# A change to a kernel

A Trainium2 kernel in raw Bass. Each change is traced through the code before it is run; then its result is given, and at the end why.

## The inputs

The reference program's inputs, by name, type and shape:

~~~text
x: float32 [32, 32, 512]
itok_Bx16_0_63: int32 [32, 16]
itok_B_207_1644: int32 [32]
itok_B_0_15: int32 [32]
condB_scale: float32 [32]
itok_Bx4096x4096_0_255: int32 [32, 512, 512]
condB_wscale: float32 [32]
itok_Bx4096_0_255: int32 [32, 512]
condB_bscale: float32 [32]
itok_B_3_7: int32 [32]
_lenS: int32 [32]
L0_cond_Wq: float32 [4096, 512]
L0_cond_Wk: float32 [1024, 512]
L0_cond_Wv: float32 [1024, 512]
L0_cond_Wo: float32 [512, 4096]
L0_cond_q_norm_w: float32 [128]
L0_cond_k_norm_w: float32 [128]
L0_cond_k_cache: float32 [64, 32, 8, 128]
L0_cond_v_cache: float32 [64, 32, 8, 128]
L1_cond_weights: float32 [16, 32, 32]
L2_cond_weight: float32 [512, 512]
L2_cond_bias: float32 [512]
L3_cond_A: float32 [8, 512, 16]
L3_cond_B: float32 [8, 16, 512]
~~~

## The kernel

This version passes the check below. Parts that the changes do not touch are left out, as marked.

~~~python
import numpy as np
import concourse.bass as bass
from concourse import mybir
from contextlib import ExitStack
F32 = mybir.dt.float32
I32 = mybir.dt.int32
BF16 = mybir.dt.bfloat16
ALU = mybir.AluOpType
ACT = mybir.ActivationFunctionType
AX = mybir.AxisListType
B, S, HID = 32, 32, 512
D, HQ, HK = 128, 32, 8
REP = HQ // HK
PAGES, PSIZE, NPP = 64, 32, 16
L = NPP * PSIZE
KEYS = L + S
P = 128
KC = HID // P
BT = P // S
TILES = B // BT
GH = 2
GROUPS = HK // GH
QH = GH * REP
ROUNDS = GROUPS * TILES
PAIRS = BT * GH
HALF = PAIRS // 2
CH = L // P
PCOLS = (CH + 1) * P
QKV = (QH + 2 * GH) * D
NORMED = QH + GH
CONDS, NAD, RANK = 16, 8, 16
SCALE = 1.0 / float(np.sqrt(D))
EPS = 1e-6
MASKED = -1e30
TWO_PI = 2.0 * np.pi
# ... lines 36 to 41 stand in the diff
    key_pos = np.concatenate([np.arange(L), np.full(S, -2.0 ** 31)]).astype(np.float32)
    inv_freq = (1.0 / np.float32(10000.0) ** (np.arange(0, D, 2, dtype=np.float32) / np.float32(D))).astype(np.float32)
    lane = np.arange(P)
    cols = np.zeros((P, 8), np.float32)
    cols[:, 0] = lane % S
    cols[:, 1] = lane // RANK
    cols[:, 2] = -0.5
    return {
        "c_ident": np.eye(P, dtype=np.float32),
        "c_key_pos": np.broadcast_to(key_pos, (P, KEYS)).copy(),
# ... lines 52 to 54 left out
def build(nc, t):
    ctx = ExitStack()
    with ctx:
        def sb(name, shape, dt=F32):
            return ctx.enter_context(nc.sbuf_tensor(name + "_sb", shape, dt))
        def sem(name):
            return ctx.enter_context(nc.semaphore(name))
        ident = sb("ident", [P, P])
        key_pos = sb("key_pos", [P, KEYS])
        cols = sb("cols", [P, 8])
        acc = sb("acc", [P, TILES, HID])
        wqkv = sb("wqkv", [P, KC, QKV])
        wo = sb("wo", [P, QH, HID])
        xT = sb("xT", [P, KC, P])
        qraw = sb("qraw", [P, NORMED, D])
        rope_a = sb("rope_a", [P, NORMED, D])
        rope_b = sb("rope_b", [P, NORMED, D])
# ... lines 72 to 80 left out
        kv = sb("kv", [P, BT, CH, 2 * GH * D])
# ... lines 82 to 89 left out
        oT = sb("oT", [P, QH, BT, S])
        page_rows = sb("page_rows", [P, GROUPS, B * CH], I32)
        rows_now = sb("rows_now", [P, BT, CH], I32)
        lens = sb("lens", [P, B])
        mask = sb("mask", [P, BT, KEYS], BF16)
        rope_c = sb("rope_c", [P, TILES, 2, D])
        rope_s = sb("rope_s", [P, TILES, 2, D])
        wT = sb("wT", [P, KC, HID])
        wq_in = sb("wq_in", [P, KC * HID], I32)
        dscale = sb("dscale", [P, B])
        small = sb("small", [P, 8, B])
        bias_row = sb("bias_row", [P, HID])
        psum = ctx.enter_context(nc.psum_tensor("psum", [P, 8 * 512], F32))
# ... lines 103 to 158 stand in the diff
                sp.wait_ge(s["v_sb"], m + 1)
                sp.sem_inc(s["sync_waits"], 1)
                sp.wait_ge(s["pv_done"], m * PAIRS)
# ... lines 162 to 181 stand in the diff
            sp.dma_start(aid_i[:], t["aid_rep"]).then_inc(s["tabs_in"], 16)
# ... lines 183 to 198 stand in the diff
                po.sem_inc(s["pool_waits"], 1)
                po.tensor_scalar(varr[:], ssq[:], 1.0 / D, EPS, ALU.mult, ALU.add).then_inc(s["var_done"], 1)
# ... lines 201 to 215 stand in the diff
                    po.sem_inc(s["pool_waits"], 1)
                    for c in range(CH):
# ... lines 218 to 228 stand in the diff
            cos_t = qrope[:, 4:8, :].rearrange("p h d -> p (h d)")
            act.wait_ge(s["angles"], 1)
            nc.scalar.activation(sin_t, sin_t, ACT.Sin)
            nc.scalar.activation(cos_t, cos_t, ACT.Sin).then_inc(s["achain"], 1)
            def take_proj(m, first=False):
# ... lines 234 to 241 stand in the diff
                nc.scalar.copy(qraw[:, QH:NORMED, :].rearrange("p h d -> p (h d)"), bank(MA, GH * D)).then_inc(s["raw_a"], 1)
                if not first:
                    act.wait_ge(s["vnew_in"], m * (16 * BT))
                nc.scalar.copy(v_nat[:], psum[:, 512 * MA + GH * D:512 * (MA + 1)]).then_inc(s["v_sb"], 1)
            def squares(m):
# ... lines 247 to 249 left out
                for h in range(NORMED):
                    ins = nc.scalar.activation(squared[:, h, :], qraw[:, h, :], ACT.Square, accum_out=ssq[:, h:h + 1])
                ins.then_inc(s["ssq_done"], 1)
            def take_queries(n):
                act.wait_ge(s["qt_psum"], 2 * n + 1)
                nc.scalar.copy(qT[:, 0].rearrange("p b (j s) -> p j b s", j=REP),
                               bank(MA).rearrange("p (j b s) -> p j b s", j=REP, b=BT)).then_inc(s["qt_sb_a"], 1)
                act.wait_ge(s["kn_psum"], n + 1)
                nc.scalar.copy(kT_new[:].rearrange("p h k -> p (h k)"), bank(MA, GH * P)).then_inc(s["kn_sb"], 1)
            def keys(n, i):
                act.wait_ge(s["kt_psum"], n * PAIRS + (i + 1))
                nc.scalar.copy(kT[:, i % 2, :], bank(KT)).then_inc(s["kt_sb"], 1)
# ... lines 262 to 266 left out
            def round_(n, last):
                for i in range(PAIRS + 2):
                    if i + 1 < PAIRS:
                        keys(n, i + 1)
                    if i < PAIRS:
                        act.wait_ge(s["s_done"], n * PAIRS + (i + 1))
# ... lines 273 to 283 stand in the diff
                if not last:
                    take_queries(n + 1)
                    keys(n + 1, 0)
                take_outputs(n, 1)
            def take_outputs(n, half):
                act.wait_ge(s["ot_psum"], 2 * n + (half + 1))
                nb = BT // 2
                nc.scalar.copy(oT[:, :, nb * half:nb * (half + 1), :].rearrange("p h b s -> p b h s"),
                               bank(MB).rearrange("p (b h s) -> p b h s", b=nb, h=QH)).then_inc(s["ot_sb"], 1)
# ... lines 293 to 303 stand in the diff
            def chained(ins):
# ... lines 305 to 318 stand in the diff
            HD = D // 2
            ang = rope_b[:, 0:4, :].rearrange("p h d -> p (h d)")
            turns = rope_b[:, 4:8, :].rearrange("p h d -> p (h d)")
            for i in range(TILES):
                chained(nc.vector.tensor_scalar(ang[:, HD * i:HD * (i + 1)], rope_a[:, 0, 0:HD], small[:, 6, i:i + 1], None, ALU.mult))
            for quarter, dst in ((0.0, qrope[:, 0:4, :]), (0.25, qrope[:, 4:8, :])):
                r = dst.rearrange("p h d -> p (h d)")
                chained(nc.vector.tensor_scalar(turns, ang, 1.0 / TWO_PI, quarter, ALU.mult, ALU.add))
                chained(nc.vector.tensor_scalar(turns, turns, ROUNDER, None, ALU.add))
                chained(nc.vector.tensor_scalar(turns, turns, -ROUNDER, None, ALU.add))
# ... lines 329 to 333 left out
                ins = nc.vector.tensor_scalar(r, r, PI_F, -PI_F, ALU.min, ALU.max)
                if not quarter:
                    chained(ins)
            ins.then_inc(s["angles"], 1)
            v.wait_ge(s["achain"], 1)
            sin_t = qrope[:, 0:4, :].rearrange("p h d -> p (h d)").rearrange("p (t d) -> p t d", t=TILES)
            cos_t = qrope[:, 4:8, :].rearrange("p h d -> p (h d)").rearrange("p (t d) -> p t d", t=TILES)
            for kind in range(2):
                w1 = rope_a[:, 1 + kind, 0:HD].unsqueeze(1).to_broadcast([P, TILES, HD])
                w2 = rope_a[:, 1 + kind, HD:D].unsqueeze(1).to_broadcast([P, TILES, HD])
                chained(nc.vector.tensor_tensor(rope_c[:, :, kind, 0:HD], cos_t, w1, ALU.mult))
# ... lines 345 to 360 stand in the diff
                    v.wait_ge(s["roped"], m)
                nc.vector.tensor_copy(qraw[:, REP:QH, :].rearrange("p h d -> p (h d)"), bank(MB)).then_inc(s["raw_v"], 1)
            def rotate(m, tile):
                v.wait_ge(s["raw_a"], 2 * m + 2)
                v.wait_ge(s["raw_v"], m + 1)
                v.wait_ge(s["ab_done"], m)
                for kind, lo, hi in ((0, 0, QH), (1, QH, NORMED)):
                    n_h = hi - lo
                    c = rope_c[:, tile, kind, :].rearrange("p a d -> p (a d)").unsqueeze(1).to_broadcast([P, n_h, D])
                    nc.vector.tensor_tensor(rope_a[:, lo:hi, :], qraw[:, lo:hi, :], c, ALU.mult)
                    for half in range(2):
                        other = 1 - half
                        sn = rope_s[:, tile, kind, HD * half:HD * (half + 1)].rearrange("p a d -> p (a d)").unsqueeze(1).to_broadcast([P, n_h, HD])
                        ins = nc.vector.tensor_tensor(rope_b[:, lo:hi, HD * half:HD * (half + 1)],
                                                      qraw[:, lo:hi, HD * other:HD * (other + 1)], sn, ALU.mult)
                ins.then_inc(s["roped"], 1)
            def add_halves(m):
                v.wait_ge(s["roped"], m + 1)
                nc.vector.tensor_tensor(rope_a[:], rope_a[:], rope_b[:], ALU.add).then_inc(s["rope_add"], 1)
            def normalise(m):
# ... lines 381 to 383 left out
                nc.vector.tensor_tensor(qrope[:], rope_a[:], rstd[:].unsqueeze(2).to_broadcast([P, NORMED, D]),
                                        ALU.mult).then_inc(s["ab_done"], 1)
            def take_queries(n):
                v.wait_ge(s["qt_psum"], 2 * n + 2)
                nc.vector.tensor_copy(qT[:, 1].rearrange("p b (j s) -> p j b s", j=REP),
                                      bank(MB).rearrange("p (j b s) -> p j b s", j=REP, b=BT)).then_inc(s["qt_sb_v"], 1)
# ... lines 390 to 402 stand in the diff
                            v.wait_ge(s["mask_done"], n * BT + (i // GH + 1))
                        if i >= 2:
                            v.wait_ge(s["p_sb"], n * PAIRS + (i - 1))
                        else:
                            v.wait_ge(s["p_sb"], n * PAIRS)
                        v.wait_ge(s["s_psum"], n * PAIRS + (i + 1))
                        v.sem_inc(s["vector_waits"], 1)
                        nc.vector.tensor_tensor_reduce(out=sc[:, i % 2, :], in0=psum[:, 512 * SC:512 * SC + KEYS],
                                                       in1=mask[:, i // GH, :], scale=-SCALE, scalar=3e38,
                                                       op0=ALU.add, op1=ALU.min,
                                                       accum_out=bias[:, i % 2:i % 2 + 1]).then_inc(s["s_done"], 1)
                    if 1 <= i <= PAIRS:
                        j = i - 1
                        if j >= 2:
                            v.wait_ge(s["pv_done"], n * PAIRS + (j - 1))
                        else:
                            v.wait_ge(s["pv_done"], n * PAIRS)
                        v.wait_ge(s["pt_psum"], n * PAIRS + (j + 1))
                        nc.vector.tensor_copy(pT[:, j % 2, :], psum[:, 512 * PT:512 * PT + PCOLS]).then_inc(s["pt_sb"], 1)
                    if not last and i >= 2 and i % GH == 0:
# ... lines 423 to 449 stand in the diff
                v.wait_ge(s["rows_v"], 2 * n + (half + 1))
                v.wait_ge(s["pv_done"], n * PAIRS + HALF * (half + 1))
# ... lines 452 to 503 stand in the diff
                    ins = mm(bank(MB if part == 1 else MA), xT[:, k, :], wqkv[:, k, 512 * part:512 * (part + 1)],
                             start=(k == 0), stop=(k == KC - 1))
                ins.then_inc(s["proj_psum"], 1)
            def keys(n, i):
                b, h = divmod(i, GH)
                if h == 0:
                    pe.wait_ge(s[f"kv_in{b}"], (n + 1) * (16 * CH))
                pe.wait_ge(s["kt_sb"], n * PAIRS + i)
                for c in range(CH):
                    ins = nc.tensor.transpose(bank(KT)[:, P * c:P * (c + 1)], kv[:, b, c, D * h:D * (h + 1)], ident[:])
                ins.then_inc(s["kt_psum"], 1)
            def queries(n, first=False):
                pe.wait_ge(s["ab_done"], n + 1)
                pe.wait_ge(s["v_sb"], n + 1)
                for j in range(REP):
                    ins = nc.tensor.transpose(bank(MA)[:, P * j:P * (j + 1)], qrope[:, j, :], ident[:])
                ins.then_inc(s["qt_psum"], 1)
                if not first:
                    pe.wait_ge(s["ot_sb"], 2 * n - 1)
                for j in range(REP):
                    ins = nc.tensor.transpose(bank(MB)[:, P * j:P * (j + 1)], qrope[:, REP + j, :], ident[:])
                ins.then_inc(s["qt_psum"], 1)
                pe.wait_ge(s["qt_sb_a"], n + 1)
# ... lines 527 to 538 stand in the diff
                    if i < PAIRS:
                        b, h = divmod(i, GH)
                        if i == 0:
                            pe.wait_ge(s["kn_sb"], n + 1)
                            pe.wait_ge(s["qt_sb_v"], n + 1)
                        pe.wait_ge(s["kt_sb"], n * PAIRS + (i + 1))
                        pe.wait_ge(s["s_done"], n * PAIRS + i)
                        mm(bank(SC), qT[:, h, b, :], kT[:, i % 2, :], start=True, stop=True)
                        mm(bank(SC + 1, S), qT[:, h, b, :], kT_new[:, h, S * b:S * (b + 1)],
                           start=True, stop=True).then_inc(s["s_psum"], 1)
                    if 1 <= i <= PAIRS:
                        j = i - 1
                        pe.wait_ge(s["p_sb"], n * PAIRS + (j + 1))
                        pe.wait_ge(s["pt_sb"], n * PAIRS + j)
                        for c in range(CH + 1):
                            ins = nc.tensor.transpose(psum[:, 512 * PT + P * c:512 * PT + P * (c + 1)],
                                                      probs[:, j % 2, P * c:P * (c + 1)], ident[:])
                        ins.then_inc(s["pt_psum"], 1)
                    if i >= 2:
                        j = i - 2
                        b, h = divmod(j, GH)
                        if j == 0:
                            pe.wait_ge(s["vnew_in"], (n + 1) * (16 * BT))
                        if j % HALF == 0:
                            pe.wait_ge(s["o_sb"], 2 * n + j // HALF)
                        pe.wait_ge(s["pt_sb"], n * PAIRS + (j + 1))
                        for c in range(CH + 1):
                            vals = kv[:, b, c, D * (GH + h):D * (GH + h + 1)] if c < CH else v_new[:, b, D * h:D * (h + 1)]
                            ins = mm(bank(O)[:, D * (j % HALF):D * (j % HALF + 1)], pT[:, j % 2, P * c:P * (c + 1)], vals,
                                     start=(c == 0), stop=(c == CH))
# ... lines 569 to 576 stand in the diff
                        outputs(n, 0)
                if not last:
# ... lines 579 to 589 stand in the diff
                if half and not last:
                    pe.wait_ge(s["qt_sb_v"], n + 2)
                elif half:
                    pe.wait_ge(s["ot_sb"], 2 * n + 1)
# ... lines 594 to 628 stand in the diff
           L2_cond_bias, L3_cond_A, L3_cond_B):
    import concourse.bacc as bacc
    from concourse.bass_utils import run_bass_kernel_spmd
    def rep(a, n=P):
        return np.broadcast_to(np.asarray(a).reshape(1, -1), (n, np.asarray(a).size))
    def by_row(a):
        a = np.asarray(a).reshape(TILES, BT, 1, -1)
        return np.broadcast_to(a, (TILES, BT, S, a.shape[-1])).reshape(TILES, P, -1).transpose(1, 0, 2)
    def weights(w, heads):
        w = np.asarray(w).reshape(GROUPS, heads // GROUPS * D, KC, P)
# ... lines 639 to 677 left out
~~~

## The check

Each version is built for the chip and then run in the instruction-level simulator with its race detector on. The run must end, and the outputs must be finite and agree with the reference within bounds. A version can fail by a data race, a semaphore race, a deadlock, NaN or inf, wrong values, a read of memory that it has not written, or a refusal by the build. The simulator fills memory that was never written with NaN and refuses most reads of bytes that still belong to an earlier tile.

## Change 1, to the kernel above

~~~diff
--- before.py
+++ after.py
@@ -36,6 +36,9 @@
 PI_1 = 6.28125
 PI_2 = float(np.float32(np.round((TWO_PI - PI_1) * 2.0 ** 22) / 2.0 ** 22))
 PI_3 = float(TWO_PI - PI_1 - PI_2)
+WAVE = 4
+WAVES = TILES // WAVE
+TAIL_STEPS = 3 + BT + 2 + KC
 ROUNDER = 1.5 * 2.0 ** 23
 PI_F = 3.1415925
 def constants():
@@ -103,56 +106,62 @@
         def bank(b, n=512):
             return psum[:, 512 * b:512 * b + n]
         SC, PT, KT, O, MA, MB = 0, 2, 4, 5, 6, 7
-        names = """consts_in params_in tabs_in xt_in w_in wo_in vnew_in wq_loaded
+        names = """consts_in params_in big_in rows_ready tabs_in xt_in w_in w1_in w2_in wo_in vnew_in wq_loaded
             pool_waits vector_waits sync_waits kv_in0 kv_in1 kv_in2 kv_in3 kv_used0 kv_used1 kv_used2 kv_used3 zeroed rows_now_in0 rows_now_in1 rows_now_in2 rows_now_in3 mix_in rows_v angles
             kt_psum kt_sb s_psum s_done p_sb pt_psum pt_sb pv_done o_sb ot_psum ot_sb
             qt_psum qt_sb_a qt_sb_v kn_psum kn_sb proj_psum raw_a raw_v v_sb
             sq_done ssq_done rstd_done ab_done roped rope_add mask_done lens_now_in var_done
-            wo_psum acc_done dw_now dw_done chain pchain achain tables
-            bq_psum cond_in l1_in bd_done f_cp f_x2p f_x2s f_x3p f_x3s f_x3tp f_x3ts f_bxp f_bxs f_yp f_out out_dma bias_done wdone tail_p""".split()
+            wo_psum acc_done dw_now dw_done chain achain
+            bq_psum cond_in l1_in f_cp f_x2p f_x2s f_x3p f_x3s f_x3tp f_x3ts f_bxp f_bxs f_yp f_out out_dma bias_done wdone tail_p""".split()
         s = {n: sem(n) for n in names}
-        x1_now = qraw[:, 0:4, :].rearrange("p h d -> p (h d)")
-        x2T = qraw[:, 4:8, :]
-        x3 = rope_a[:, 0:4, :].rearrange("p h d -> p (h d)")
-        x3T = rope_a[:, 4:8, :]
-        y = rope_b[:, 0:4, :].rearrange("p h d -> p (h d)")
-        bx = rope_b[:, 4, :]
-        mix = rope_b[:, 6, :]
+        bcol = sb("bcol", [P, 8])
+        mix_all = sb("mix_all", [P, TILES, S])
+        cond_i = sb("cond_i", [P, TILES], I32)
+        mix_rows = sb("mix_rows", [P, TILES], I32)
+        aid_i = sb("aid_i", [P, B * S], I32)
+        x1_now, x2T, x3, x3T = (kv[:, j] for j in range(4))
+        x2T = x2T.rearrange("p t (k n) -> p t k n", k=KC)
+        x3T = x3T.rearrange("p t (k n) -> p t k n", k=KC)
+        y = wo[:, 0:WAVE, :]
+        bx = wo[:, WAVE, :].rearrange("p (t n) -> p t n", t=WAVE)
+        mix = aid_i[:].bitcast(F32).rearrange("p (t n) -> p t n", t=TILES)
         bT = wqkv[:, 0, 0:KC * P].rearrange("p (k r) -> p k r", k=KC)
         aT = wqkv[:, 1, 0:HID]
         adapter = wqkv[:, 2, 0:B * S]
         bq_i = wqkv[0:B, 3, 0:HID].bitcast(I32)
         bq_f = wqkv[0:B, 3, HID:2 * HID]
         wb = wqkv[0:B, 3, 2 * HID:2 * HID + P]
-        bcol = sb("bcol", [P, 8])
-        mix_all = sb("mix_all", [P, TILES, S])
-        cond_i = sb("cond_i", [P, TILES], I32)
-        mix_rows = sb("mix_rows", [P, TILES], I32)
-        aid_i = sb("aid_i", [P, B * S], I32)
         block = ctx.enter_context(nc.Block())
         @block.sync
         def _(sp):
-            sp.dma_start(ident[:], t["c_ident"]).then_inc(s["consts_in"], 16)
-            sp.dma_start(key_pos[:], t["c_key_pos"]).then_inc(s["consts_in"], 16)
-            sp.dma_start(cols[:], t["c_cols"]).then_inc(s["consts_in"], 16)
+            sp.dma_start(cols[:], t["c_cols"]).then_inc(s["params_in"], 16)
             sp.dma_start(kT[:, 0, 0:B * CH].bitcast(I32), t["tbl_rep"]).then_inc(s["params_in"], 16)
             sp.dma_start(small[:, 0, :].bitcast(I32), t["len_rep"]).then_inc(s["params_in"], 16)
             sp.dma_start(small[:, 1, 0:TILES].bitcast(I32), t["pos_rep"]).then_inc(s["params_in"], 16)
             sp.dma_start(cond_i[:], t["cond_rep"]).then_inc(s["params_in"], 16)
-            sp.dma_start(small[:, 2, :], t["scale_rep"]).then_inc(s["params_in"], 16)
-            sp.dma_start(small[:, 3, :], t["wscale_rep"]).then_inc(s["params_in"], 16)
-            sp.dma_start(small[:, 4, :].bitcast(I32), t["zp_rep"]).then_inc(s["params_in"], 16)
             sp.dma_start(rope_a[:, 0, 0:D // 2], t["c_inv_freq"]).then_inc(s["params_in"], 16)
             sp.dma_start(rope_a[:, 1, :], t["q_norm_rep"]).then_inc(s["params_in"], 16)
             sp.dma_start(rope_a[:, 2, :], t["k_norm_rep"]).then_inc(s["params_in"], 16)
-            sp.dma_start(acc[:], t["x_nat"]).then_inc(s["params_in"], 16)
-            sp.dma_start(wT[:], t["weightT"]).then_inc(s["params_in"], 16)
-            sp.dma_start(bias_row[:], t["bias_rep"]).then_inc(s["params_in"], 16)
-            sp.wait_ge(s["tables"], 1)
+            sp.dma_start(xT[:], t["xT"][0]).then_inc(s["xt_in"], 16)
+            for part in range(3):
+                cs = slice(512 * part, 512 * (part + 1))
+                sp.dma_start(wqkv[:, :, cs], t["wqkv"][0][:, :, cs]).then_inc(s[("w_in", "w1_in", "w2_in")[part]], 16)
+            sp.dma_start(ident[:], t["c_ident"]).then_inc(s["consts_in"], 16)
+            sp.dma_start(key_pos[:], t["c_key_pos"]).then_inc(s["big_in"], 16)
+            sp.dma_start(small[:, 2, :], t["scale_rep"]).then_inc(s["big_in"], 16)
+            sp.dma_start(small[:, 3, :], t["wscale_rep"]).then_inc(s["big_in"], 16)
+            sp.dma_start(small[:, 4, :].bitcast(I32), t["zp_rep"]).then_inc(s["big_in"], 16)
+            sp.dma_start(wT[:], t["weightT"]).then_inc(s["big_in"], 16)
+            sp.dma_start(bias_row[:], t["bias_rep"]).then_inc(s["big_in"], 16)
+            sp.dma_start(acc[:], t["x_nat"]).then_inc(s["big_in"], 16)
+            sp.dma_start(wo[:], t["wo"][0]).then_inc(s["wo_in"], 16)
+            sp.wait_ge(s["zeroed"], 2)
             def load_round(m, i):
                 sp.wait_ge(s["proj_psum"], m * 3)
                 sp.sem_inc(s["sync_waits"], 1)
                 sp.dma_start(xT[:], t["xT"][bass.ds(i, 1)].rearrange("a p k n -> p (a k) n")).then_inc(s["xt_in"], 16)
+                deltas_and_values(m - 1)
+            def deltas_and_values(m):
                 sp.wait_ge(s["dw_done"], m)
                 sp.sem_inc(s["sync_waits"], 1)
                 sp.dma_start(wq_in[:], t["wq"][bass.ds(m, 1)].rearrange("a p n -> (a p) n")).then_inc(s["wq_loaded"], 16)
@@ -162,20 +171,22 @@
                 sp.sem_inc(s["sync_waits"], 1)
                 for b in range(BT):
                     sp.dma_start(v_new[0:S, b, :], v_nat[S * b:S * (b + 1), :]).then_inc(s["vnew_in"], 16)
-            with sp.Fori(0, GROUPS) as g:
+            with sp.Fori(1, TILES) as i:
+                load_round(i, i)
+            with sp.Fori(1, GROUPS) as g:
                 sp.wait_ge(s["proj_psum"], g * (3 * TILES))
                 sp.sem_inc(s["sync_waits"], 1)
                 sp.dma_start(wqkv[:], t["wqkv"][bass.ds(g, 1)].rearrange("a p k n -> p (a k) n")).then_inc(s["w_in"], 16)
-                sp.wait_ge(s["w_in"], (g + 1) * 16)
+                sp.wait_ge(s["w_in"], g * 16 + 16)
                 sp.sem_inc(s["sync_waits"], 1)
                 load_round(g * TILES, 0)
+                load_round(g * TILES + 1, 1)
                 sp.wait_ge(s["wo_psum"], g * TILES)
                 sp.sem_inc(s["sync_waits"], 1)
                 sp.dma_start(wo[:], t["wo"][bass.ds(g, 1)].rearrange("a p h n -> p (a h) n")).then_inc(s["wo_in"], 16)
-                sp.wait_ge(s["wo_in"], (g + 1) * 16)
-                sp.sem_inc(s["sync_waits"], 1)
-                with sp.Fori(1, TILES) as i:
+                with sp.Fori(2, TILES) as i:
                     load_round(g * TILES + i, i)
+            deltas_and_values(ROUNDS - 1)
             sp.wait_ge(s["proj_psum"], 3 * ROUNDS)
             sp.dma_start(bT, t["B_all"]).then_inc(s["tabs_in"], 16)
             sp.dma_start(aT, t["A_all"]).then_inc(s["tabs_in"], 16)
@@ -183,16 +194,17 @@
             sp.dma_start(bq_i, t["bq"]).then_inc(s["tabs_in"], 16)
             sp.dma_start(bcol[0:B, 0:1], t["scale_col"]).then_inc(s["tabs_in"], 16)
             sp.dma_start(bcol[0:B, 1:2], t["bscale_col"]).then_inc(s["tabs_in"], 16)
-            with sp.Fori(0, TILES) as i:
-                sp.wait_ge(s["f_out"], i + 1)
-                sp.sem_inc(s["sync_waits"], 1)
-                sp.dma_start(t["out"][bass.ds(i, 1)].rearrange("a p n -> (a p) n"), y).then_inc(s["out_dma"], 16)
+            with sp.Fori(0, WAVES) as w:
+                for j in range(WAVE):
+                    sp.wait_ge(s["f_out"], w * WAVE + (j + 1))
+                    sp.sem_inc(s["sync_waits"], 1)
+                    sp.dma_start(t["out"][bass.ds(w * WAVE + j, 1)].rearrange("a p n -> (a p) n"), y[:, j, :]).then_inc(s["out_dma"], 16)
             sp.wait_ge(s["out_dma"], 16 * TILES)
         @block.gpsimd
         def _(po):
             po.memset(probs[:], 0.0).then_inc(s["zeroed"], 1)
             po.memset(v_new[:], 0.0).then_inc(s["zeroed"], 1)
-            po.wait_ge(s["tables"], 1)
+            po.wait_ge(s["rows_ready"], 1)
             rows = page_rows[:].rearrange("p g c -> p (g c)")
             def inverse_root(m1):
                 po.wait_ge(s["ssq_done"], m1)
@@ -201,15 +213,11 @@
                 po.wait_ge(s["var_done"], m1)
                 po.sem_inc(s["pool_waits"], 1)
                 po.tensor_tensor(rstd[:], varr[:], cols[:, 2:3].to_broadcast([P, NORMED]), ALU.pow).then_inc(s["rstd_done"], 1)
-            for i in range(TILES):
-                po.indirect_dma_start(out=mix_all[:, i, :], out_offset=None, in_=t["mix"],
-                                      in_offset=bass.IndirectOffsetOnAxis(ap=mix_rows[:, i:i + 1], axis=0)
-                                      ).then_inc(s["mix_in"], 16)
-            inverse_root(1)
-            def round_(n, last):
+            def gather(n, first=False):
                 for b in range(BT):
-                    po.wait_ge(s[f"kv_used{b}"], n - 1)
-                    po.sem_inc(s["pool_waits"], 1)
+                    if not first:
+                        po.wait_ge(s[f"kv_used{b}"], n - 1)
+                        po.sem_inc(s["pool_waits"], 1)
                     po.tensor_copy(rows_now[:, b, :], rows[:, bass.ds((n - 1) * (BT * CH) + b * CH, CH)]
                                    ).then_inc(s[f"rows_now_in{b}"], 1)
                     po.wait_ge(s[f"rows_now_in{b}"], n)
@@ -218,11 +226,17 @@
                         po.indirect_dma_start(out=kv[:, b, c, :], out_offset=None, in_=t["kv"],
                                               in_offset=bass.IndirectOffsetOnAxis(ap=rows_now[:, b, c:c + 1], axis=0)
                                               ).then_inc(s[f"kv_in{b}"], 16)
-                if not last:
-                    inverse_root(n + 1)
-            with po.Fori(1, ROUNDS) as n:
-                round_(n, False)
-            round_(ROUNDS, True)
+            gather(1, True)
+            for i in range(TILES):
+                po.indirect_dma_start(out=mix_all[:, i, :], out_offset=None, in_=t["mix"],
+                                      in_offset=bass.IndirectOffsetOnAxis(ap=mix_rows[:, i:i + 1], axis=0)
+                                      ).then_inc(s["mix_in"], 16)
+            inverse_root(1)
+            inverse_root(2)
+            with po.Fori(2, ROUNDS) as n:
+                gather(n)
+                inverse_root(n + 1)
+            gather(ROUNDS)
         @block.scalar
         def _(act):
             sin_t = qrope[:, 0:4, :].rearrange("p h d -> p (h d)")
@@ -234,8 +248,6 @@
                 act.wait_ge(s["proj_psum"], 3 * m + 1)
                 if not first:
                     act.wait_ge(s["roped"], m)
-                else:
-                    act.wait_ge(s["tables"], 1)
                 nc.scalar.copy(qraw[:, 0:REP, :].rearrange("p h d -> p (h d)"), bank(MA)).then_inc(s["raw_a"], 1)
             def take_kv(m, first=False):
                 act.wait_ge(s["proj_psum"], 3 * m + 3)
@@ -273,11 +285,11 @@
                         act.wait_ge(s["pt_psum"], n * PAIRS + (i - 1 if i >= 2 else 0))
                         nc.scalar.activation(probs[:, i % 2, 0:KEYS], sc[:, i % 2, :], ACT.Exp, bias=bias[:, i % 2:i % 2 + 1],
                                              scale=-1.0, accum_out=sums[:, i:i + 1]).then_inc(s["p_sb"], 1)
-                    if i == 0 and not last:
+                    if i == 1 and not last:
                         take_proj(n + 1)
-                    if i == 2 and not last:
+                    if i == 3 and not last:
                         take_kv(n + 1)
-                    if i == 3 and not last:
+                    if i == 4 and not last:
                         squares(n + 1)
                     if i == 6:
                         take_outputs(n, 0)
@@ -293,11 +305,18 @@
             with act.Fori(0, ROUNDS - 1) as n:
                 round_(n, False)
             round_(ROUNDS - 1, True)
-            with act.Fori(0, TILES) as i:
-                act.wait_ge(s["f_x2p"], i + 1)
-                nc.scalar.copy(x2T.rearrange("p k n -> p (k n)"), bank(0)).then_inc(s["f_x2s"], 1)
-                act.wait_ge(s["f_x3tp"], i + 1)
-                nc.scalar.copy(x3T.rearrange("p k n -> p (k n)"), bank(2)).then_inc(s["f_x3ts"], 1)
+            act.wait_ge(s["pv_done"], ROUNDS * PAIRS)
+            with act.Fori(0, WAVES) as w:
+                act.wait_ge(s["acc_done"], w + (ROUNDS - WAVES + 1))
+                act.wait_ge(s["f_x2p"], w * WAVE)
+                for j in range(WAVE):
+                    nc.scalar.copy(x1_now[:, j, :], acc[:, bass.ds(w * WAVE + j, 1), :].rearrange("p a n -> p (a n)")).then_inc(s["f_cp"], 1)
+                for j in range(WAVE):
+                    act.wait_ge(s["f_x2p"], w * WAVE + (j + 1))
+                    nc.scalar.copy(x2T[:, j].rearrange("p k n -> p (k n)"), bank(j % 2)).then_inc(s["f_x2s"], 1)
+                for j in range(WAVE):
+                    act.wait_ge(s["f_x3tp"], w * WAVE + (j + 1))
+                    nc.scalar.copy(x3T[:, j].rearrange("p k n -> p (k n)"), bank(4 + j % 2)).then_inc(s["f_x3ts"], 1)
         @block.vector
         def _(v):
             link = [0]
@@ -305,14 +324,16 @@
                 link[0] += 1
                 ins.then_inc(s["chain"], 1)
                 v.wait_ge(s["chain"], link[0])
-            v.wait_ge(s["consts_in"], 16 * 3)
-            v.wait_ge(s["params_in"], 16 * 13)
+            v.wait_ge(s["params_in"], 16 * 8)
             tbl = kT[:, 0, 0:B * CH].bitcast(I32)
             row_f = kT[:, 1, 0:B * CH]
             chained(nc.vector.tensor_scalar(row_f, tbl, float(PSIZE), cols[:, 0:1], ALU.mult, ALU.add))
             for g in range(GROUPS):
                 chained(nc.vector.tensor_scalar(page_rows[:, g, :], row_f, float(g * PAGES * PSIZE), None, ALU.add))
-            chained(nc.vector.tensor_copy(lens[:], small[:, 0, :].bitcast(I32)))
+            chained(nc.vector.tensor_copy(small[:, 5, 0:TILES], cond_i[:]))
+            chained(nc.vector.tensor_scalar(mix_rows[:], small[:, 5, 0:TILES], float(S), cols[:, 0:1], ALU.mult, ALU.add))
+            nc.vector.tensor_copy(lens[:], small[:, 0, :].bitcast(I32)).then_inc(s["rows_ready"], 1)
+            v.wait_ge(s["rows_ready"], 1)
             pos_i = small[:, 1, 0:TILES].bitcast(I32)
             chained(nc.vector.tensor_copy(small[:, 5, 0:TILES], pos_i))
             chained(nc.vector.tensor_scalar(small[:, 6, 0:TILES], small[:, 5, 0:TILES], cols[:, 0:1], None, ALU.add))
@@ -345,16 +366,14 @@
                 chained(nc.vector.tensor_tensor(rope_c[:, :, kind, HD:D], cos_t, w2, ALU.mult))
                 chained(nc.vector.scalar_tensor_tensor(rope_s[:, :, kind, 0:HD], sin_t, -1.0, w2, ALU.mult, ALU.mult))
                 chained(nc.vector.tensor_tensor(rope_s[:, :, kind, HD:D], sin_t, w1, ALU.mult))
-            chained(nc.vector.tensor_tensor(dscale[:], small[:, 2, :], small[:, 3, :], ALU.mult))
-            chained(nc.vector.tensor_copy(small[:, 5, :], small[:, 4, :].bitcast(I32)))
-            chained(nc.vector.tensor_tensor(small[:, 6, :], small[:, 5, :], small[:, 2, :], ALU.mult))
-            chained(nc.vector.tensor_reduce(small[:, 7, 0:1], small[:, 6, :], AX.X, ALU.add))
-            chained(nc.vector.tensor_scalar(wT[:], wT[:], small[:, 7, 0:1], None, ALU.add))
-            chained(nc.vector.tensor_scalar(bias_row[:], bias_row[:], small[:, 7, 0:1], None, ALU.add))
-            chained(nc.vector.tensor_copy(small[:, 5, 0:TILES], cond_i[:]))
-            chained(nc.vector.tensor_scalar(mix_rows[:], small[:, 5, 0:TILES], float(S), cols[:, 0:1], ALU.mult, ALU.add))
-            v.wait_ge(s["zeroed"], 2)
-            v.memset(small[:, 0, 0:1], 0.0).then_inc(s["tables"], 1)
+            def delta_scales():
+                v.wait_ge(s["big_in"], 16 * 7)
+                chained(nc.vector.tensor_tensor(dscale[:], small[:, 2, :], small[:, 3, :], ALU.mult))
+                chained(nc.vector.tensor_copy(small[:, 5, :], small[:, 4, :].bitcast(I32)))
+                chained(nc.vector.tensor_tensor(small[:, 6, :], small[:, 5, :], small[:, 2, :], ALU.mult))
+                chained(nc.vector.tensor_reduce(small[:, 7, 0:1], small[:, 6, :], AX.X, ALU.add))
+                chained(nc.vector.tensor_scalar(wT[:], wT[:], small[:, 7, 0:1], None, ALU.add))
+                chained(nc.vector.tensor_scalar(bias_row[:], bias_row[:], small[:, 7, 0:1], None, ALU.add))
             def take_proj(m, first=False):
                 v.wait_ge(s["proj_psum"], 3 * m + 2)
                 if not first:
@@ -390,13 +409,18 @@
             def set_mask(b, batch):
                 nc.vector.tensor_scalar(mask[:, b, :], key_pos[:], lens[:, batch], MASKED, ALU.is_ge, ALU.mult).then_inc(s["mask_done"], 1)
             take_proj(0, True)
+            rotate(0, slice(0, 1))
+            add_halves(0)
+            v.wait_ge(s["big_in"], 16 * 7)
             for b in range(BT):
                 set_mask(b, slice(b, b + 1))
-            rotate(0, slice(0, 1))
-            add_halves(0)
             normalise(0)
             take_queries(0)
-            def round_(n, next_tile, last):
+            def add_output(n):
+                v.wait_ge(s["wo_psum"], n + 1)
+                a = acc[:, bass.ds(n % TILES, 1), :].rearrange("p a n -> p (a n)")
+                nc.vector.tensor_tensor(a, bank(MB), a, ALU.add).then_inc(s["acc_done"], 1)
+            def round_(n, next_tile, last, first=False):
                 for i in range(PAIRS + 2):
                     if i < PAIRS:
                         if i % GH == 0:
@@ -423,27 +447,30 @@
                         b = i // GH - 1
                         set_mask(b, bass.ds((n + 1) % TILES * BT + b, 1))
                     if i == 0:
-                        v.wait_ge(s["dw_done"], n)
+                        if first:
+                            delta_scales()
+                        else:
+                            v.wait_ge(s["dw_done"], n)
                         v.wait_ge(s["wq_loaded"], 16 * (n + 1))
                         wflat = wT[:].rearrange("p k n -> p (k n)")
-                        nc.vector.scalar_tensor_tensor(wflat, wq_in[:], dscale[:, bass.ds(n, 1)] if not last else dscale[:, n:n + 1], wflat, ALU.mult, ALU.add).then_inc(s["dw_done"], 1)
-                    if i == 2 and not last:
+                        nc.vector.scalar_tensor_tensor(wflat, wq_in[:], dscale[:, bass.ds(n, 1)], wflat, ALU.mult, ALU.add).then_inc(s["dw_done"], 1)
+                        if not first:
+                            add_output(n - 1)
+                    if i == 3 and not last:
                         take_proj(n + 1)
-                    if i == 3 and not last:
+                    if i == 4 and not last:
                         rotate(n + 1, next_tile)
-                    if i == 4 and not last:
+                    if i == 5 and not last:
                         add_halves(n + 1)
                     if i == 5:
                         outputs(n, 0)
-                    if i == 6 and not last:
+                    if i == 7 and not last:
                         normalise(n + 1)
+                    if i == 3 and last:
+                        prepare_tail()
                 outputs(n, 1)
                 if not last:
                     take_queries(n + 1)
-                v.wait_ge(s["wo_psum"], n + 1)
-                tile = bass.ds(n % TILES, 1) if last is not True else slice(TILES - 1, TILES)
-                a = acc[:, tile, :].rearrange("p a n -> p (a n)")
-                nc.vector.tensor_tensor(a, bank(MA), a, ALU.add).then_inc(s["acc_done"], 1)
             def outputs(n, half):
                 v.wait_ge(s["p_sb"], n * PAIRS + HALF * (half + 1))
                 nc.vector.reciprocal(inv[:, HALF * half:HALF * (half + 1)], sums[:, HALF * half:HALF * (half + 1)]).then_inc(s["rows_v"], 1)
@@ -452,52 +479,56 @@
                 nc.vector.tensor_tensor(o_nat[:], bank(O).rearrange("p (i d) -> p i d", i=HALF),
                                         inv[:, HALF * half:HALF * (half + 1)].unsqueeze(2).to_broadcast([P, HALF, D]),
                                         ALU.mult).then_inc(s["o_sb"], 1)
-            with v.Fori(0, ROUNDS - 1) as n:
+            prepared = [0]
+            def prepare(ins):
+                prepared[0] += 1
+                ins.then_inc(s["tail_p"], 1)
+                v.wait_ge(s["tail_p"], prepared[0])
+            def prepare_tail():
+                v.wait_ge(s["tabs_in"], 16 * 6)
+                prepare(nc.vector.tensor_copy(adapter, aid_i[:]))
+                prepare(nc.vector.tensor_scalar(adapter, adapter, cols[:, 1:2], None, ALU.is_equal))
+                v.wait_ge(s["mix_in"], 16 * TILES)
+                prepare(nc.vector.tensor_copy(mix, ident[:].unsqueeze(1).to_broadcast([P, TILES, P])))
+                for b in range(BT):
+                    r = slice(S * b, S * (b + 1))
+                    prepare(nc.vector.tensor_tensor(mix[r, :, S * b:S * (b + 1)], mix_all[r],
+                                                    ident[r, S * b:S * (b + 1)].unsqueeze(1).to_broadcast([S, TILES, S]), ALU.add))
+                prepare(nc.vector.tensor_copy(bq_f, bq_i))
+                prepare(nc.vector.tensor_tensor(bcol[0:B, 3:4], bcol[0:B, 0:1], bcol[0:B, 1:2], ALU.mult))
+                nc.vector.tensor_copy(wb, bcol[0:B, 3:4].to_broadcast([B, P])).then_inc(s["wdone"], 1)
+            round_(0, slice(1, 2), False, True)
+            with v.Fori(1, ROUNDS - 1) as n:
                 round_(n, bass.ds((n + 1) % TILES, 1), False)
             round_(ROUNDS - 1, None, True)
-            link[0] = 0
-            def tail(ins):
-                link[0] += 1
-                ins.then_inc(s["tail_p"], 1)
-                v.wait_ge(s["tail_p"], link[0])
-            v.wait_ge(s["tabs_in"], 16 * 6)
-            tail(nc.vector.tensor_copy(adapter, aid_i[:]))
-            tail(nc.vector.tensor_scalar(adapter, adapter, cols[:, 1:2], None, ALU.is_equal))
-            tail(nc.vector.tensor_copy(bq_f, bq_i))
-            tail(nc.vector.tensor_tensor(bcol[0:B, 3:4], bcol[0:B, 0:1], bcol[0:B, 1:2], ALU.mult))
-            nc.vector.tensor_copy(wb, bcol[0:B, 3:4].to_broadcast([B, P])).then_inc(s["wdone"], 1)
+            for k in range(KC):
+                prepare(nc.vector.tensor_tensor(wT[:, k, P * k:P * (k + 1)], wT[:, k, P * k:P * (k + 1)], ident[:], ALU.add))
+            add_output(ROUNDS - 1)
             v.wait_ge(s["bq_psum"], 1)
-            tail(nc.vector.tensor_tensor(bias_row[:], bank(5), bias_row[:], ALU.add))
-            for k in range(KC):
-                tail(nc.vector.tensor_tensor(wT[:, k, P * k:P * (k + 1)], wT[:, k, P * k:P * (k + 1)], ident[:], ALU.add))
-            v.wait_ge(s["mix_in"], 16 * TILES)
-            with v.Fori(0, TILES) as i:
-                v.wait_ge(s["f_x2p"], i)
-                v.tensor_copy(x1_now, acc[:, bass.ds(i, 1), :].rearrange("p a n -> p (a n)")).then_inc(s["f_cp"], 1)
-                nc.vector.tensor_copy(mix, ident[:]).then_inc(s["bd_done"], 1)
-                v.wait_ge(s["bd_done"], i * (BT + 1) + 1)
-                for b in range(BT):
-                    r = slice(S * b, S * (b + 1))
-                    nc.vector.tensor_tensor(mix[r, S * b:S * (b + 1)], ident[r, S * b:S * (b + 1)], mix_all[r, bass.ds(i, 1), :].rearrange("p a c -> p (a c)"), ALU.add).then_inc(s["bd_done"], 1)
-                v.wait_ge(s["f_x3p"], i + 1)
-                nc.vector.tensor_tensor(x3, bank(1), bias_row[:], ALU.add).then_inc(s["f_x3s"], 1)
-                v.wait_ge(s["f_bxp"], i + 1)
-                nc.vector.tensor_tensor(bx, bank(3, P), adapter[:, bass.ds(i * P, P)], ALU.mult).then_inc(s["f_bxs"], 1)
-                v.wait_ge(s["f_x3s"], i + 1)
-                v.wait_ge(s["f_yp"], i + 1)
-                v.wait_ge(s["out_dma"], 16 * i)
-                nc.vector.tensor_tensor(y, bank(4), x3, ALU.add).then_inc(s["f_out"], 1)
+            prepare(nc.vector.tensor_tensor(bias_row[:], bank(5), bias_row[:], ALU.add))
+            with v.Fori(0, WAVES) as w:
+                for j in range(WAVE):
+                    v.wait_ge(s["f_x3p"], w * WAVE + (j + 1))
+                    nc.vector.tensor_tensor(x3[:, j, :], bank(2 + j % 2), bias_row[:], ALU.add).then_inc(s["f_x3s"], 1)
+                v.wait_ge(s["f_bxp"], w + 1)
+                nc.vector.tensor_tensor(bx.rearrange("p t n -> p (t n)"), bank(6), adapter[:, bass.ds(w * (WAVE * P), WAVE * P)],
+                                        ALU.mult).then_inc(s["f_bxs"], 1)
+                v.wait_ge(s["f_x3s"], (w + 1) * WAVE)
+                v.wait_ge(s["out_dma"], w * (16 * WAVE))
+                for j in range(WAVE):
+                    v.wait_ge(s["f_yp"], w * WAVE + (j + 1))
+                    nc.vector.tensor_tensor(y[:, j, :], bank(7 - j % 2), x3[:, j, :], ALU.add).then_inc(s["f_out"], 1)
         @block.tensor
         def _(pe):
             mm = nc.tensor.matmul
-            def project(m, part, first=False):
+            def project(m, part, first=False, second=False):
+                if first:
+                    pe.wait_ge(s[("w_in", "w1_in", "w2_in")[part]], 16)
                 if part == 0:
                     pe.wait_ge(s["xt_in"], 16 * (m + 1))
-                    if not first:
+                elif part == 1:
+                    if not (first or second):
                         pe.wait_ge(s["acc_done"], m - 1)
-                elif part == 1:
-                    if not first:
-                        pe.wait_ge(s["ot_sb"], 2 * (m - 1))
                 else:
                     pe.wait_ge(s["raw_a"], 2 * m + 1)
                 for k in range(KC):
@@ -527,12 +558,12 @@
                 for h in range(GH):
                     ins = nc.tensor.transpose(bank(MA)[:, P * h:P * (h + 1)], qrope[:, QH + h, :], ident[:])
                 ins.then_inc(s["kn_psum"], 1)
-            pe.wait_ge(s["consts_in"], 16 * 3)
             for part in range(3):
                 project(0, part, True)
+            pe.wait_ge(s["consts_in"], 16)
             queries(0, True)
             keys(0, 0)
-            def round_(n, last):
+            def round_(n, last, first=False):
                 for i in range(PAIRS + 2):
                     if i + 1 < PAIRS:
                         keys(n, i + 1)
@@ -569,8 +600,10 @@
                             if h == GH - 1 and c == CH - 1:
                                 ins.then_inc(s[f"kv_used{b}"], 1)
                         ins.then_inc(s["pv_done"], 1)
-                    if i in (0, 1, 2) and not last:
-                        project(n + 1, i)
+                    if i == 0 and not first:
+                        output_projection(n - 1)
+                    if i in (1, 2, 3) and not last:
+                        project(n + 1, i - 1, False) if not first else project(1, i - 1, False, True)
                     if i == 6:
                         if not last:
                             pe.wait_ge(s["raw_v"], n + 2)
@@ -579,11 +612,11 @@
                     queries(n + 1)
                     keys(n + 1, 0)
                 outputs(n, 1, last)
+            def output_projection(n):
                 pe.wait_ge(s["ot_sb"], 2 * n + 2)
-                if not last:
-                    pe.wait_ge(s["kn_sb"], n + 2)
+                pe.wait_ge(s["wo_in"], (n // TILES + 1) * 16)
                 for h in range(QH):
-                    ins = mm(bank(MA), oT[:, h].rearrange("p b s -> p (b s)"), wo[:, h, :], start=(h == 0), stop=(h == QH - 1))
+                    ins = mm(bank(MB), oT[:, h].rearrange("p b s -> p (b s)"), wo[:, h, :], start=(h == 0), stop=(h == QH - 1))
                 ins.then_inc(s["wo_psum"], 1)
             def outputs(n, half, last=False):
                 pe.wait_ge(s["o_sb"], 2 * n + (half + 1))
@@ -594,35 +627,51 @@
                 for j in range(HALF):
                     ins = nc.tensor.transpose(bank(MB)[:, P * j:P * (j + 1)], o_nat[:, j, :], ident[:])
                 ins.then_inc(s["ot_psum"], 1)
-            with pe.Fori(0, ROUNDS - 1) as n:
+            round_(0, False, True)
+            with pe.Fori(1, ROUNDS - 1) as n:
                 round_(n, False)
             round_(ROUNDS - 1, True)
+            output_projection(ROUNDS - 1)
             pe.wait_ge(s["wdone"], 1)
+            pe.wait_ge(s["pt_sb"], ROUNDS * PAIRS)
+            pe.wait_ge(s["o_sb"], 2 * ROUNDS)
             mm(bank(5), wb, bq_f, start=True, stop=True).then_inc(s["bq_psum"], 1)
-            pe.wait_ge(s["tail_p"], 5 + KC)
-            with pe.Fori(0, TILES) as i:
-                pe.wait_ge(s["f_cp"], i + 1)
-                pe.wait_ge(s["bd_done"], (i + 1) * (BT + 1))
-                pe.wait_ge(s["f_x2s"], i)
-                for k in range(KC):
-                    ins = mm(bank(0)[:, P * k:P * (k + 1)], x1_now[:, P * k:P * (k + 1)], mix, start=True, stop=True)
-                ins.then_inc(s["f_x2p"], 1)
-                pe.wait_ge(s["f_x2s"], i + 1)
-                for k in range(KC):
-                    ins = mm(bank(1), x2T[:, k, :], wT[:, k, :], start=(k == 0), stop=(k == KC - 1))
-                ins.then_inc(s["f_x3p"], 1)
-                pe.wait_ge(s["f_x3s"], i + 1)
-                pe.wait_ge(s["f_x3ts"], i)
-                for k in range(KC):
-                    ins = nc.tensor.transpose(bank(2)[:, P * k:P * (k + 1)], x3[:, P * k:P * (k + 1)], ident[:])
-                ins.then_inc(s["f_x3tp"], 1)
-                pe.wait_ge(s["f_x3ts"], i + 1)
-                for k in range(KC):
-                    ins = mm(bank(3, P), bT[:, k, :], x3T[:, k, :], start=(k == 0), stop=(k == KC - 1))
+            with pe.Fori(0, WAVES) as w:
+                for j in range(WAVE):
+                    pe.wait_ge(s["f_cp"], w * WAVE + (j + 1))
+                    if j >= 2:
+                        pe.wait_ge(s["f_x2s"], w * WAVE + (j - 1))
+                    for k in range(KC):
+                        ins = mm(bank(j % 2)[:, P * k:P * (k + 1)], x1_now[:, j, P * k:P * (k + 1)],
+                                 mix[:, bass.ds(w * WAVE + j, 1), :].rearrange("p a n -> p (a n)"), start=True, stop=True)
+                    ins.then_inc(s["f_x2p"], 1)
+                pe.wait_ge(s["tail_p"], TAIL_STEPS)
+                for j in range(WAVE):
+                    pe.wait_ge(s["f_x2s"], w * WAVE + (j + 1))
+                    if j >= 2:
+                        pe.wait_ge(s["f_x3s"], w * WAVE + (j - 1))
+                    for k in range(KC):
+                        ins = mm(bank(2 + j % 2), x2T[:, j, k, :], wT[:, k, :], start=(k == 0), stop=(k == KC - 1))
+                    ins.then_inc(s["f_x3p"], 1)
+                for j in range(WAVE):
+                    pe.wait_ge(s["f_x3s"], w * WAVE + (j + 1))
+                    if j >= 2:
+                        pe.wait_ge(s["f_x3ts"], w * WAVE + (j - 1))
+                    for k in range(KC):
+                        ins = nc.tensor.transpose(bank(4 + j % 2)[:, P * k:P * (k + 1)], x3[:, j, P * k:P * (k + 1)], ident[:])
+                    ins.then_inc(s["f_x3tp"], 1)
+                for j in range(WAVE):
+                    pe.wait_ge(s["f_x3ts"], w * WAVE + (j + 1))
+                    if j == 0:
+                        pe.wait_ge(s["f_out"], w * WAVE)
+                    for k in range(KC):
+                        ins = mm(bank(6)[:, P * j:P * (j + 1)], bT[:, k, :], x3T[:, j, k, :], start=(k == 0), stop=(k == KC - 1))
                 ins.then_inc(s["f_bxp"], 1)
-                pe.wait_ge(s["f_bxs"], i + 1)
-                pe.wait_ge(s["f_out"], i)
-                mm(bank(4), bx, aT, start=True, stop=True).then_inc(s["f_yp"], 1)
+                pe.wait_ge(s["f_bxs"], w + 1)
+                for j in range(WAVE):
+                    if j >= 2:
+                        pe.wait_ge(s["f_out"], w * WAVE + (j - 1))
+                    mm(bank(7 - j % 2), bx[:, j, :], aT, start=True, stop=True).then_inc(s["f_yp"], 1)
 def kernel(x, itok_Bx16_0_63, itok_B_207_1644, itok_B_0_15, condB_scale, itok_Bx4096x4096_0_255, condB_wscale,
            itok_Bx4096_0_255, condB_bscale, itok_B_3_7, _lenS, L0_cond_Wq, L0_cond_Wk, L0_cond_Wv, L0_cond_Wo,
            L0_cond_q_norm_w, L0_cond_k_norm_w, L0_cond_k_cache, L0_cond_v_cache, L1_cond_weights, L2_cond_weight,
~~~

### Trace

1. Hunks in order.
- Constants: WAVE=4, WAVES=2, TAIL_STEPS=3+4+2+4=13.
- Semaphores: adds big_in, rows_ready, w1_in, w2_in; drops tables, pchain, bd_done. x1_now, x2T, x3, x3T now alias kv; y and bx alias wo; mix aliases aid_i.
- Sync prologue: params_in 8 loads; first xT, wqkv in three parts, ident, big_in 7 loads, wo; waits zeroed 2.
- Sync loop: load_round(m) calls deltas_and_values(m-1); the wait on wo_in leaves sync; output in waves.
- Pool: gather(1) first; inverse_root(1), (2), then gather(n), inverse_root(n+1).
- Scalar: the tables wait goes; steps move one later; tail copies x1_now, x2T, x3T.
- Vector: setup split, delta_scales, add_output from MB, prepare_tail at i==3 of the last round, wave tail.
- PE: per-part weight waits, output_projection into MB at i==0 of the next round, wave tail on banks 0 to 7.

Numbers: TILES=8, ROUNDS=32, PAIRS=8, CH=4, BT=4.

2. Counts. params_in: cols, tbl, len, pos, cond, inv_freq, two norms = 8, matching `16 * 8`. big_in: key_pos, three small rows, wT, bias_row, acc = 7, matching `16 * 7`. tail_p: 3+4+2 in prepare_tail, 4 diagonal adds = 13, and the bias_row add makes 14. PE's wait on 13 covers wT; bias_row is read only by vector, after its own wait on 14. Each count agrees.

3. Prologue without tables. Does project(0) read loaded weights? It waits on w_in, w1_in, w2_in at 16 and xt_in at 16. Does scalar `keys(0,0)` overwrite kT while vector still reads tbl and row_f? PE issues keys(0,0) after `queries(0, True)`, which waits ab_done 1, which follows the chained setup on vector. v_new loads follow `zeroed` 2 on sync. PE's reads of probs follow pv-side loads or ssq/rstd through pool, which comes after the memsets in pool order and whose memsets were completed as seen by sync; rstd_done is raised by a later pool instruction. The probs write on scalar at Exp depends on kv_in, which pool issues after its `rows_now_in` wait. Vector itself no longer waits on zeroed or consts_in; its ident reads in prepare_tail follow s_psum, which follows PE's `consts_in` wait.

4. Sync loop. load_round(1): waits proj_psum 3, loads xT, then deltas(0): dw_done 0, v_sb 1, pv_done 0. load_round(m+1): proj_psum 3m+3 arrives at i==3 of round m-1; v_sb m+1 comes from take_kv(m) in round m-1; pv_done 8m at its end. vnew for m is needed at i==2 of round m, and wq(m) at i==0 of round m needs only dw_done m. xT(m+2) is issued after pv_done 8m... of round m-1 and proj_psum 3m+6 requires xT(m+1), already issued. No cycle. Group edge g=1: wqkv reload waits proj_psum 24 and sync waits w_in 32, so xt_in for m=8 implies the weights. wo reload waits wo_psum 8, raised at i==0 of round 8, after load_round(9), whose waits (proj_psum 27, v_sb 9, pv_done 64) all fall in round 7. PE's output_projection(8) waits wo_in 32. Closed.

5. Pool order. inverse_root(2) needs ssq_done 2 from round 0, which needs only gather(1). gather(n) waits kv_used n-1 from round n-2, and inverse_root(n+1) needs squares in round n-1, which needs gather(n), already issued. Live.

6. Bank MB and MA. output_projection(n-1) waits ot_sb 2n, the scalar read of outputs(n-1,1). Vector's take_queries(n) read of MB was awaited by `qt_sb_v n+1` in outputs(n-1,1) and again at i==0. For `second`, MB's last reader is take_queries(0), awaited at i==0. outputs(n,0) writes MB after raw_v n+2; in the last round there is no such wait, but o_sb comes from vector after add_output(30) in program order and after later vector waits on its own semaphores (rows_v), so completion follows. project part 0 writes MA at i==1 after `kn_sb n+1` at i==0. Deadlock test: vector at i==0 waits wo_psum n after s_done; PE at i==0 raises it after s_psum, needing only ot_sb and wo_in. Fine.

oT: scalar take_outputs(n,0) overwrites oT after ot_psum 2n+1, raised by a PE transpose issued after output_projection(n-1); matmuls complete in program order, as the Trainium skill page "PSUM — Partial Sum Buffer" states. Ordered.

7. prepare_tail. adapter, bq_f, wb alias wqkv; tabs_in follows sync's proj_psum 96. Sync reaches the tables only after deltas(31) with pv_done 248, from round 30; vector waits at i==3 of round 31. No cycle. mix overwrites aid_i after the chained copy into adapter. mix is [128,8,128] over 1024 words; fits. Operands mix_all[r] and ident[r] start on the same partition.

8. Tail aliasing on kv. kv[:, j] is [128,4,512]. Scalar writes x1_now and x2T after pv_done 256. Vector writes x3 after f_x3p, later still. Wave 1: x1_now waits f_x2p 4; x2T written after f_x2p 5, a PE op after the readers.

9. acc read. Scalar waits acc_done w+31. Wave 0 reads tiles 0 to 3, written by add_output(24..27), acc_done 28; covered. Wave 1 waits 32. Good. acc_done 31 does not cover prepare_tail, so: who orders mix before PE reads it? PE waited `wdone` 1, raised after the chained mix writes. Closed.

10. y and bx on wo. wo is [128,8,512]; y rows 0 to 3, bx row 4. Vector writes after wo_psum 32. Wave 1 y waits out_dma 64, the full count of all four stores; sync cannot issue store 5 before f_out 5. bx in wave 1 follows f_bxp 2, after wave 0's readers on PE.

11. Tail banks. Bank 5 bq matmul: o_sb 64 covers the O read. Bank 5 is next written by x3T transpose j=1 after f_x3s 2, which follows the bias_row add. Banks 0, 1: s_done readers finished before pt_sb 256; wave 1 j=0,1 has no f_x2s wait, but f_cp 5 comes from scalar after those copies, and PE waited f_x2s 4 in wave 0. Banks 2, 3: PE waited f_x3s 4 earlier. Banks 4, 5: f_x3ts 4 waited; kt_sb earlier. Bank 6: wave 0 MA's last reader was awaited at kn_sb; wave 1 waits f_out 4. y j=0 writes bank 7: wave 0 reader add_output(31), completed before f_bxs; wave 1 f_out 4. y j=1 writes bank 6 after f_bxs w+1. j=2,3 wait f_out. The four groups in bank 6 run one after another, so each first_mm clears only finished groups' bits.

12. Operand legality. The mix operand with `bass.ds(w * WAVE + j, 1)` is the moving side with a register offset; `n // TILES` appears in a PE wait. The Trainium skill does not say whether these lower; `%` on the loop value exists already.

13. Weighing. No certain fault was found. The riskiest new access is the MB reuse by output_projection, closed by `ot_sb 2n+2` and `acc_done m-1`; the weakest remaining point is the pool memset of probs against scalar's first Exp, with the vector `zeroed` wait gone, ordered through v_sb-independent pool chains only. The forecast is a pass, with a data race as the runner-up.

Verdict before the run: it passes the check (chance of passing: 62 in 100).

### Result

The version passed the check.

## Why change 1 passed

A near version failed with a data race:

~~~text
PsumBankConflict: PSUM bank conflict (core 0): DVE READ(psum) and the earlier PE WRITE(psum) both use PSUM bank 6, partitions 0-31, and nothing orders them: the earlier instruction is PE instruction #5375 and engine DVE is only synchronized with PE instructions through #5365.
Prior Instruction I-2352 :  PE Matmult out=[dt.float32@psum_set+3456:[[4096, 128], [1, 128]]] in=[dt.float32@kv_sb_set+7808:[[8192, 128], [1, 128]], dt.float32@wqkv_sb_set+128:[[6144, 128], [1, 128]]] start_tensor_calc=False stop_tensor_calc=False tile_size=(128, 128) tile_position=(0, 0) 
[cut]
~~~

From that version to this one:

~~~diff
--- before.py
+++ after.py
@@ -511,8 +511,7 @@
                     v.wait_ge(s["f_x3p"], w * WAVE + (j + 1))
                     nc.vector.tensor_tensor(x3[:, j, :], bank(2 + j % 2), bias_row[:], ALU.add).then_inc(s["f_x3s"], 1)
-                for j in range(WAVE):
-                    v.wait_ge(s["f_bxp"], w * WAVE + (j + 1))
-                    nc.vector.tensor_tensor(bx[:, j, :], bank(6)[:, P * j:P * (j + 1)], adapter[:, bass.ds((w * WAVE + j) * P, P)],
-                                            ALU.mult).then_inc(s["f_bxs"], 1)
+                v.wait_ge(s["f_bxp"], w + 1)
+                nc.vector.tensor_tensor(bx.rearrange("p t n -> p (t n)"), bank(6), adapter[:, bass.ds(w * (WAVE * P), WAVE * P)],
+                                        ALU.mult).then_inc(s["f_bxs"], 1)
                 v.wait_ge(s["f_x3s"], (w + 1) * WAVE)
                 v.wait_ge(s["out_dma"], w * (16 * WAVE))
@@ -668,7 +667,7 @@
                     for k in range(KC):
                         ins = mm(bank(6)[:, P * j:P * (j + 1)], bT[:, k, :], x3T[:, j, k, :], start=(k == 0), stop=(k == KC - 1))
-                    ins.then_inc(s["f_bxp"], 1)
-                for j in range(WAVE):
-                    pe.wait_ge(s["f_bxs"], w * WAVE + (1 if j == 0 else WAVE))
+                ins.then_inc(s["f_bxp"], 1)
+                pe.wait_ge(s["f_bxs"], w + 1)
+                for j in range(WAVE):
                     if j >= 2:
                         pe.wait_ge(s["f_out"], w * WAVE + (j - 1))
~~~

The weakest place was PSUM bank 6 in the wave tail. PE writes four accumulation groups there, `bank(6)[:, P * j:P * (j + 1)]` for j = 0 to 3, and VectorE reads them to form `bx`. The rule comes from the Trainium skill page "PSUM — Partial Sum Buffer": two engines on one bank × quadrant at once collide, even on disjoint columns.

This version raises `f_bxp` once per wave, on the last matmul of j = 3. VectorE waits `v.wait_ge(s["f_bxp"], w + 1)` and reads all of `bank(6)` in one instruction. PE writes bank 6 again, as `bank(7 - j % 2)` with j = 1, only after `pe.wait_ge(s["f_bxs"], w + 1)`.

The near version raised `f_bxp` after each j, so VectorE could read one slice while PE wrote a later one. In its message I-2352 writes `psum_set+3456`, which is 6×512+384, the j = 3 slice. Its operands `kv_sb_set+7808` (3×2048+3×512+128) and `wqkv_sb_set+128` are `x3T[:, 3, 1, :]` and `bT[:, 1, :]`. VectorE is synchronized only through #5365, and the write is #5375. The message is cut before the reading instruction, but the code fixes it as the `bx` multiply of an earlier slice. VectorE's only other tail reads of bank 6 are the `y` adds. These wait on `f_yp`, raised after all four groups of their wave, and PE waits on `f_out` before it writes the next wave's groups. By that page, such an overlap on a chip raises PSUM_COLLISION (not run).

The trace in hindsight. Step 11 came nearest: it closed the rewrites of bank 6 through `f_bxs` and `f_out`, but never tested VectorE's read of bank 6 against PE's four groups, the pair the near version lost. Step 13 ranked MB as riskiest instead.

Step 5 holds: `ssq_done` n+1 comes from `squares(n)`, which runs in round n-1, and that round needs `gather(n)`, already issued.



On the `probs` memset of step 3 the race detector found no fault. Step 12's doubt about `n // TILES` is settled: it builds.

To carry over. When several matmul groups are packed into column slices of one PSUM bank on the same quadrants, and PE does not wait for the read between them, check that the reading engine waits for the last group in that bank, not only for its own slice. Check also that PE waits for that read before it writes the bank again.
